# A change to a kernel

A Trainium2 kernel in raw Bass. Each change is traced through the code before it is run; then its result is given, and at the end why.

## The inputs

The reference program's inputs, by name, type and shape:

~~~text
L0_attn_x: float32 [8, 512, 128]
L0_attn_gamma: float32 [128]
L0_attn_beta: float32 [128]
L0_attn_w_ih: float32 [768, 128]
L0_attn_w_hh: float32 [768, 256]
L0_attn_b_ih: float32 [768]
L0_attn_b_hh: float32 [768]
L0_attn_w_out: float32 [128, 256]
L0_attn_b_out: float32 [128]
L0_ffn_gate_W: float32 [8, 128]
L0_ffn_gate_b: float32 [8]
L0_ffn_wi_W: float32 [512, 128]
L0_ffn_wi_b: float32 [512]
L0_ffn_wo_W: float32 [128, 512]
L0_ffn_wo_b: float32 [128]
L0_ffn_lora_A: float32 [8, 4, 128]
L0_ffn_lora_B: float32 [8, 512, 4]
L1_attn_W_in: float32 [1040, 128]
L1_attn_b_in: float32 [1040]
L1_attn_in_ln_w: float32 [128]
L1_attn_in_ln_b: float32 [128]
L1_attn_W_out: float32 [128, 256]
L1_attn_out_ln_w: float32 [128]
L1_attn_out_ln_b: float32 [128]
L1_attn_smear_factor: float32 [16]
L1_attn_log_scale: float32 [16]
L1_ffn_w_gate: int32 [384, 128]
L1_ffn_w_up: int32 [384, 128]
L1_ffn_w_down: int32 [128, 384]
~~~

## The kernel

This version passes the check below. Parts that the changes do not touch are left out, as marked.

~~~python
from contextlib import ExitStack
import concourse.bass as bass
from concourse import mybir
F32 = mybir.dt.float32
BF16 = mybir.dt.bfloat16
FP16 = mybir.dt.float16
I32 = mybir.dt.int32
U32 = mybir.dt.uint32
ALU = mybir.AluOpType
ACT = mybir.ActivationFunctionType
AX = mybir.AxisListType
P = 128
B, S, D = 8, 512, 128
NT = S // P
H = 256
# ... lines 16 to 18 left out
HEADS, DH = 16, 16
# ... lines 20 to 24 left out
U = 4
NSTEP = HC * B
class Signal:
    def __init__(self, sem, per=1, credit=0):
        self.sem, self.per, self.credit = sem, per, credit
    def value(self, eng, b, k=None):
        v = b * self.per + (self.credit + (self.per if k is None else k))
        return v if isinstance(v, int) else eng.snap(v)
    def before(self, eng, b):
        return self.value(eng, b, 0)
def build(nc, x_d, gamma_d, beta_d, w_ih_d, w_hh_d, b_ih_d, b_hh_d, w_out_d, b_out_d,
# ... lines 36 to 39 left out
    with top:
        def sb(ctx, name, shape, dt=F32):
            return ctx.enter_context(nc.sbuf_tensor(name, shape, dt))
        X = sb(top, "X", [P, B * NT, D])
        MV = sb(top, "MV", [P, B * NT, 2])
        R1 = sb(top, "R1", [P, B * NT])
        RR = sb(top, "RR", [P, B * NT])
# ... lines 47 to 50 left out
        wihT = sb(top, "wihT", [P, 3 * H])
# ... lines 52 to 78 left out
        S_gru = kscale[:, 2:3]
        bX = sb(top, "bX", [P, 6])
        PS = top.enter_context(nc.psum_tensor("PS", [P, 8, 512], F32))
        def signal(name, per=1, credit=0):
            return Signal(top.enter_context(nc.semaphore(name)), per, credit)
        passed = signal("passed").sem
        warmed = signal("tanh_table_loaded")
        def hold(eng, sem, value):
            eng.wait_ge(sem, value)
            eng.sem_inc(passed, 1)
        def x_moments(dve, s_t, m, st, mv, kept):
            with dve.Fori(0, B) as b:
                for t in range(NT):
                    dve.bn_stats(s_t[:, t, :], X[:, bass.ds(dve.snap(b * NT + t), 1), :].rearrange("p o d -> p (o d)")).then_inc(st.sem, 1)
# ... lines 93 to 96 left out
                dve.tensor_scalar(MV[:, bass.ds(dve.snap(b * NT), NT), :], m[:, :, :], 1.0, None, ALU.mult).then_inc(kept.sem, 1)
# ... lines 98 to 104 left out
        XI = sb(xi_scope, "XI", [P, S + 2 * U, 6, B])
        ctx = ExitStack()
        with ctx:
            staging = HS[:, :, :, :].rearrange("p s c b -> p (s c b)")
            taken = [0]
            def stage(shape, dt=F32):
# ... lines 111 to 113 left out
                at = staging[:, taken[0]:taken[0] + n]
                taken[0] += n
                at = at if dt == F32 else at.bitcast(dt)
                return at if len(shape) == 1 else at.rearrange("p (c k) -> p c k", c=shape[0])
# ... lines 118 to 139 left out
            YN = sb(ctx, "YN", [P, NT, D])
            YT = sb(ctx, "YT", [P, S])
# ... lines 142 to 160 left out
            yT_ps = signal("yT_ps", 1, 1)
            yT_ready = signal("yT_ready", 1, 1)
            xi_ps = signal("xi_ps", 6, 6)
            xi_v = signal("xi_by_vector", 3, 3)
            xi_a = signal("xi_by_scalar", 3, 3)
            gru_jobs = [(s_hh[:, c, kc * P:(kc + 1) * P], whhT[:, kc, c * P:(c + 1) * P], 0.25 if c >= 4 else 0.5)
                        for c in range(6) for kc in range(HC)]
            gru_jobs += [(s_ih[:, c, :], wihT[:, c * P:(c + 1) * P], 1.0) for c in range(6)]
# ... lines 169 to 183 left out
            def _(sp):
                sp.dma_start(s_hh, w_hh_d.rearrange("(c p) k -> p c k", p=P)).then_inc(loads_gru.sem, 16)
                sp.dma_start(s_ih, w_ih_d.rearrange("(c p) k -> p c k", p=P)).then_inc(loads_gru.sem, 16)
                for b in range(B):
                    sp.dma_start(X[:, b * NT:(b + 1) * NT, :],
# ... lines 189 to 205 left out
            def _(pool):
# ... lines 207 to 213 left out
                pool.memset(XI[:, S:, :, :], 0.0).then_inc(consts.sem, 1)
# ... lines 215 to 220 left out
                pool.tensor_copy(identb[:, :], ident[:, :]).then_inc(consts.sem, 1)
                pool.affine_select(out=sel8[:, :], in_=sel8[:, :], compare_op=ALU.is_ge, fill=0.0, base=DH - 1,
                                   pattern=[[-1, P]], channel_multiplier=DH).then_inc(consts.sem, 1)
                pool.wait_ge(loads_rest.sem, 16 * N_REST)
                pool.tensor_scalar(s_g[:, :, :], s_gi[:, :, :], 1.0 / 127.0, None, ALU.mult).then_inc(casts.sem, 1)
                pool.tensor_scalar(s_d[:, :], s_di[:, :], 1.0 / 127.0, None, ALU.mult).then_inc(casts.sem, 1)
                pool.wait_ge(mv_kept.sem, B)
                pool.tensor_scalar(rt[:, :], MV[:, :, 1], EPS, None, ALU.add).then_inc(pool_step, 1)
                pool.wait_ge(pool_step, 1)
                pool.tensor_tensor(R1[:, :], rt[:, :], half[:, :], ALU.pow).then_inc(pool_step, 1)
                pool.wait_ge(pool_step, 2)
                pool.tensor_tensor(rt[:, :], R1[:, :], R1[:, :], ALU.mult).then_inc(pool_step, 1)
                pool.wait_ge(pool_step, 3)
                pool.tensor_tensor(rt[:, :], rt[:, :], MV[:, :, 1], ALU.mult).then_inc(pool_step, 1)
                pool.wait_ge(pool_step, 4)
                pool.tensor_scalar(rt[:, :], rt[:, :], EPS, None, ALU.add).then_inc(pool_step, 1)
                pool.wait_ge(pool_step, 5)
                pool.tensor_tensor(rt[:, :], rt[:, :], half[:, :], ALU.pow).then_inc(pool_step, 1)
                pool.wait_ge(pool_step, 6)
                pool.tensor_tensor(RR[:, :], rt[:, :], R1[:, :], ALU.mult).then_inc(rstd.sem, 1)
            @block.tensor
            def _(pe):
                def turn(i):
                    src, dst, _ = alljobs[i]
                    k, m = src.shape[0], src.shape[1]
                    if i >= 8:
                        pe.wait_ge(kept.sem, i - 7)
                    pe.transpose(PS[0:m, i % 8, 0:k], src, ident[0:k, 0:k]).then_inc(turned.sem, 1)
                pe.wait_ge(consts.sem, 11)
                pe.wait_ge(loads_gru.sem, 32)
                for i in range(NG):
                    turn(i)
                pe.wait_ge(loads_rest.sem, 16 * N_REST)
                pe.wait_ge(casts.sem, 2)
                for i in range(NG, NJ):
                    turn(i)
                pe.wait_ge(kept.sem, NJ)
                pe.wait_ge(sc_v.sem, 1)
                pe.transpose(PS[0:1, 0, 0:P], mx[:, :], ident[:, :]).then_inc(sc_p.sem, 1)
                pe.wait_ge(sc_v.sem, 4)
                pe.matmul(PS[:, 1, 0:1], onesr[:, :], mrow[:, :], start=True, stop=True).then_inc(sc_p.sem, 1)
# ... lines 262 to 281 stand in the diff
                    act.dma_start(dst, src.rearrange("(c p) -> p c", c=c),
                                   allow_slow_non_contiguous=True).then_inc(loads_rest.sem, 16)
                def row(dst, src):
                    act.dma_start(dst, src.partition_broadcast(P)).then_inc(loads_rest.sem, 16)
                col(gam[:, :], gamma_d, 1)
                col(bet[:, :], beta_d, 1)
                col(bih[:, :], b_ih_d, 6)
                col(bhh[:, :], b_hh_d, 6)
                col(wib[:, :], wi_b_d, FC)
                col(bqk[:, :], b_in_d[0:2 * DE], 4)
                col(ilw[:, :], in_ln_w_d, 1)
                col(ilb[:, :], in_ln_b_d, 1)
                row(bout[:, :], b_out_d)
                row(gateb[:, :], gate_b_d)
                row(wob[:, :], wo_b_d)
                row(bvpy[:, :], b_in_d[2 * DE:])
                row(olw[:, :], out_ln_w_d)
                row(olb[:, :], out_ln_b_d)
                act.dma_start(hs8[:, 0:2], smear_d.rearrange("(c h) -> h c", c=2),
                               allow_slow_non_contiguous=True).then_inc(loads_rest.sem, 16)
                act.dma_start(hs8[:, 2:4], log_scale_d.rearrange("(c h) -> h c", c=2),
                               allow_slow_non_contiguous=True).then_inc(loads_rest.sem, 16)
                act.wait_ge(consts.sem, 11)
                act.activation(warm[:, :], half[:, 0:1], ACT.Tanh).then_inc(sc_a.sem, 1)
                act.wait_ge(loads_rest.sem, 16 * N_REST)
                act.activation(hs8[:, 4:6], hs8[:, 2:4], ACT.Exp, scale=-2.0).then_inc(sc_a.sem, 1)
                act.wait_ge(sc_a.sem, 2)
                act.activation(hs8[:, 2:4], hs8[:, 0:2], ACT.Exp, scale=-1.0).then_inc(sc_a.sem, 1)
                act.wait_ge(sc_a.sem, 3)
                act.activation(hs8[:, 0:2], hs8[:, 0:2], ACT.Exp).then_inc(sc_a.sem, 1)
                for s in (yT_ready, xi_a):
                    act.sem_inc(s.sem, s.credit)
                act.wait_ge(bx.sem, 1)
                with act.Fori(0, B) as b:
                    act.wait_ge(yT_ps.sem, yT_ps.value(act, b))
                    act.wait_ge(xi_ps.sem, xi_ps.before(act, b))
                    act.activation(YT[:, :], PS[:, 0, :], ACT.Identity, scale=gam[:, 0:1],
                                   bias=bet[:, 0:1]).then_inc(yT_ready.sem, 1)
                    for c in (0, 2, 4):
                        act.wait_ge(xi_ps.sem, xi_ps.value(act, b, c + 1))
                        act.activation(XI[:, 0:S, c, bass.ds(b, 1)].rearrange("p s o -> p (s o)"), PS[:, 1 + c, :], ACT.Identity,
                                       scale=S_gru, bias=bX[:, c:c + 1]).then_inc(xi_a.sem, 1)
            @block.vector
            def _(dve):
                dve.wait_ge(loads_x.sem, 16 * B)
                def keep(i):
                    src, dst, f = alljobs[i]
                    dve.wait_ge(turned.sem, i + 1)
                    dve.tensor_scalar(dst, PS[0:src.shape[1], i % 8, 0:src.shape[0]], f, None,
                                      ALU.mult).then_inc(kept.sem, 1)
                x_moments(dve, STb, MVb, stats, aggr, mv_kept)
                for i in range(NJ):
                    keep(i)
                dve.wait_ge(kept.sem, NJ)
                dve.tensor_reduce(mx[:, :], whhT[:, :, :].rearrange("p a b -> p (a b)"), AX.X, ALU.max,
                                  apply_absolute_value=True).then_inc(sc_v.sem, 1)
                dve.wait_ge(sc_p.sem, 1)
                dve.tensor_reduce(mrow[:, :], PS[0:1, 0, 0:P], AX.X, ALU.max).then_inc(sc_v.sem, 1)
                dve.wait_ge(sc_v.sem, 2)
                dve.tensor_scalar(mrow[:, :], mrow[:, :], 2.0 ** -60, None, ALU.max).then_inc(sc_v.sem, 1)
                dve.wait_ge(sc_v.sem, 3)
                dve.tensor_scalar(mrow[:, :].bitcast(I32), mrow[:, :].bitcast(I32), 0x7f800000, None,
                                  ALU.bitwise_and).then_inc(sc_v.sem, 1)
                dve.wait_ge(sc_p.sem, 2)
                dve.tensor_scalar(kscale[:, 0:1], PS[:, 1, 0:1], 2.0 ** -15, None, ALU.mult).then_inc(sc_v.sem, 1)
                dve.tensor_scalar(kscale[:, 1:2], PS[:, 1, 0:1], 2.0 ** -14, None, ALU.mult).then_inc(sc_v.sem, 1)
                dve.wait_ge(sc_v.sem, 6)
                dve.reciprocal(kscale[:, 2:3], kscale[:, 1:2]).then_inc(sc_v.sem, 1)
                dve.wait_ge(sc_a.sem, 4)
                dve.tensor_scalar(hs8[:, 0:4], hs8[:, 0:4], 1.0, None, ALU.add).then_inc(hv.sem, 1)
                dve.tensor_scalar(hs8[:, 4:6], hs8[:, 4:6], float(DH) ** -0.5, None, ALU.mult).then_inc(hv.sem, 1)
                dve.wait_ge(hv.sem, 2)
                dve.reciprocal(hs8[:, 0:4], hs8[:, 0:4]).then_inc(hv.sem, 1)
                dve.wait_ge(sc_p.sem, 3)
                dve.tensor_copy(qsc[:, :], PS[:, 2, 0:6]).then_inc(sc_v.sem, 1)
                dve.wait_ge(sc_v.sem, 8)
                flat = lambda w: w[:, :, :].rearrange("p a b -> p (a b)")
                dve.tensor_scalar(flat(whhT), flat(whhT), S_gru, None, ALU.mult).then_inc(sc_v.sem, 1)
                dve.wait_ge(sc_v.sem, 9)
                dve.tensor_copy(flat(W1), flat(whhT)).then_inc(sc_v.sem, 1)
                dve.wait_ge(sc_v.sem, 10)
                dve.tensor_tensor(flat(W2), flat(whhT), flat(W1), ALU.subtract).then_inc(sc_v.sem, 1)
                dve.tensor_tensor(bih[:, 0:4], bih[:, 0:4], bhh[:, 0:4], ALU.add).then_inc(sc_v.sem, 1)
                dve.wait_ge(sc_v.sem, 12)
                dve.tensor_scalar(bX[:, :], bih[:, :], S_gru, None, ALU.mult).then_inc(bx.sem, 1)
# ... lines 367 to 383 stand in the diff
            XS = sb(ctx, "XS", [P, 2, U, 6, B])
            HR = sb(ctx, "HR", [P, 2, U, NSTEP])
            G1 = sb(ctx, "G1", [P, HC, B], FP16)
            G2 = sb(ctx, "G2", [P, HC, B], FP16)
            tr = sb(ctx, "tr", [P, NSTEP])
            tz = sb(ctx, "tz", [P, NSTEP])
            u_ = sb(ctx, "u_", [P, NSTEP])
            v_ = sb(ctx, "v_", [P, NSTEP])
            n_ = sb(ctx, "n_", [P, NSTEP])
            zg = sb(ctx, "zg", [P, NSTEP])
            zn = sb(ctx, "zn", [P, NSTEP])
            warm = sb(ctx, "warm2", [P, 1])
            free = sb(ctx, "free", [P, 2])
            pR = PS[:, 0:2, :]
            pZ = PS[:, 2:4, :]
            pN = PS[:, 4:6, :]
            xs_in = [signal(f"xs_in{p}") for p in range(2)]
            hr_out = [signal(f"hr_out{p}") for p in range(2)]
            bh_start = signal("bh_start")
            bh_ready = signal("bh_ready")
            injected = signal("injected")
            r_ps = signal("r_ps")
            hn_tr = signal("hn_ps_and_tr")
            z_ps = signal("z_ps")
            tz_ready = signal("tz_ready")
            u_ready = signal("u_ready")
            v_ready = signal("v_ready")
            n_ready = signal("n_ready")
            zg_ready = signal("zg_ready")
            zn_ready = signal("zn_ready")
            g1_ready = signal("g1_ready")
            g_ready = signal("g_ready")
            g2_ready = signal("g2_ready")
            block = ctx.enter_context(nc.Block())
            @block.sync
            def _(sp):
                for p in range(2):
                    sp.dma_start(XS[:, p], XI[:, p * U:(p + 1) * U]).then_inc(xs_in[p].sem, 16)
                with sp.Fori(0, S // (2 * U)) as q:
                    for p in range(2):
                        sp.wait_ge(g_ready.sem, sp.snap(q * (2 * U) + U * (p + 1)))
                        at = sp.snap(q * (2 * U) + U * p)
                        sp.dma_start(HS[:, bass.ds(at, U)].rearrange("p u c b -> p u (c b)"),
                                     HR[:, p]).then_inc(hr_out[p].sem, 16)
                        sp.dma_start(XS[:, p], XI[:, bass.ds(sp.snap(q * (2 * U) + U * (p + 2)), U)]).then_inc(xs_in[p].sem, 16)
# ... lines 429 to 432 left out
            def _(pe):
# ... lines 434 to 436 left out
                def product(gate, p, k, mc, kc, W, G):
                    bank, g = gates[gate]
                    w = (HC * g + mc) * P
                    o = NSTEP * k + B * mc
                    return pe.matmul(bank[:, p, o:o + B], W[:, kc, w:w + P], G[:, kc, :],
                                     start=False, stop=True, skip_group_check=True)
# ... lines 443 to 450 left out
                with pe.Fori(0, S // (2 * U)) as q:
                    for p in range(2):
                        for k in range(U):
                            n = pe.snap(q * (2 * U) + (p * U + k + 1))
                            pe.wait_ge(g1_ready.sem, n)
                            for w in by_g1:
                                product("r", p, k, *w, G1)
                            for w in by_g1[:3]:
                                product("n", p, k, *w, G1)
                            pe.wait_ge(g2_ready.sem, n)
                            for w in by_g2:
                                last = product("r", p, k, *w, G2)
                            last.then_inc(r_ps.sem, 1)
                            for w in by_g1[3:]:
                                product("n", p, k, *w, G1)
                            for w in by_g2:
                                last = product("n", p, k, *w, G2)
                            last.then_inc(hn_tr.sem, 1)
                            for w in by_g1:
                                product("z", p, k, *w, G1)
                            for w in by_g2:
                                last = product("z", p, k, *w, G2)
                            last.then_inc(z_ps.sem, 1)
                            if k == 1:
                                pe.wait_ge(xs_in[1 - p].sem, pe.snap(q * 16 + 16 * (p + 1)))
# ... lines 476 to 478 left out
            def _(act):
# ... lines 480 to 484 left out
                with act.Fori(0, S // (2 * U)) as q:
                    for p in range(2):
                        for k in range(U):
                            n = act.snap(q * (2 * U) + (p * U + k + 1))
# ... lines 489 to 496 left out
            def _(dve):
# ... lines 498 to 501 left out
                dve.tensor_scalar(bhh[:, 4:6], bhh[:, 4:6], S_gru, 0.5, ALU.mult, ALU.mult).then_inc(bh_start.sem, 1)
# ... lines 503 to 509 left out
                def step(q, p, k):
                    n = dve.snap(q * (2 * U) + (p * U + k + 1))
                    n2 = dve.snap(q * (4 * U) + 2 * (p * U + k + 1))
# ... lines 513 to 529 left out
                with dve.Fori(0, S // (2 * U)) as q:
                    for p in range(2):
                        for k in range(U):
                            if k == 0:
                                dve.wait_ge(hr_out[p].sem, dve.snap(q * 16 + 16))
# ... lines 535 to 541 left out
        with ctx:
# ... lines 543 to 597 left out
            def pipeline(eng, early, both, late):
                early(0)
                with eng.Fori(0, B - 1) as b:
                    both(b, eng.snap(b + 1))
# ... lines 602 to 622 left out
            def _(pe):
                pe.sem_inc(gy.sem, gy.credit)
# ... lines 625 to 677 left out
            def _(act):
                act.activation(warm[:, :], half[:, 0:1], ACT.Tanh).then_inc(warmed.sem, 1)
                act.sem_inc(inter.sem, inter.credit)
                def states(b):
                    act.wait_ge(gy.sem, gy.before(act, b))
                    for c in range(HC):
                        one = slice(b, b + 1) if isinstance(b, int) else bass.ds(b, 1)
                        act.activation(HB[:, c, :], HS[:, :, c, one].rearrange("p s o -> p (s o)"),
# ... lines 686 to 705 left out
            def _(dve):
# ... lines 707 to 713 left out
                def normal(i, dst, src, b, done):
                    _, m, _, r_s = sets[i]
                    dve.wait_ge(rs[i].sem, rs[i].value(dve, b))
                    for t in range(NT):
                        dve.tensor_scalar(dst[:, t, :], src(t), m[:, t, 0:1], r_s[:, t:t + 1],
                                          ALU.subtract, ALU.mult).then_inc(done.sem, 1)
                def at(b, n, t=0):
                    return slice(b * NT + t, b * NT + t + n) if isinstance(b, int) else bass.ds(dve.snap(b * NT + t), n)
                def tiles(b):
                    return X[:, at(b, NT), :]
                def tile(b):
                    return lambda t: X[:, at(b, 1, t), :].rearrange("p o d -> p (o d)")
                def block_input(b):
                    for t in range(NT):
                        dve.tensor_scalar(X0[:, t, :], tile(b)(t), MV[:, at(b, 1, t), 0:1].rearrange("p o k -> p (o k)"),
                                          R1[:, at(b, 1, t)], ALU.subtract, ALU.mult).then_inc(x0.sem, 1)
# ... lines 730 to 780 left out
        KM, KF = 99, 102
        NG4 = HEADS // 4
        ctx = ExitStack()
        with ctx:
# ... lines 785 to 787 left out
            QS = sb(ctx, "QS", [KF, 2, HEADS, S], BF16)
            KS = sb(ctx, "KS", [KF, 2, HEADS, S], BF16)
# ... lines 790 to 835 left out
            acon = signal("att_consts")
            acon2 = signal("q_bias_ready")
# ... lines 838 to 892 left out
            def sequences(eng, project, maxima, rows_of_maxima, slot, output):
# ... lines 894 to 916 left out
                with eng.Fori(0, B // 2 - 1) as q:
                    for k in range(2):
                        body(eng.snap(q * 2 + (k + 1)), 1 - k, eng.snap(q * 2 + k), eng.snap(q * 2 + (k + 2)))
# ... lines 920 to 922 left out
                    output(B - 1, 1, s)
            def group_before(b, g, before):
                return (b, g - 1) if g else (before, NG4 - 1)
            @block.sync
            def _(sp):
                def project(b, p):
                    at = bass.ds(b, 1)
                    one = lambda ap: ap.rearrange("o a n -> (o a) n") if len(ap.shape) == 3 else ap.rearrange("o s a n -> (o s) a n")
                    def head_rows(dram, s):
                        return one(dram[at])[s, :, :].rearrange("(h d) n -> d h n", d=DH)
                    for n, (parts, dram, stack, order, out) in enumerate(
                            ((PQ, qd, QS, (0, 0, 0, 1, 1, 2), q_out), (PK, kd, KS, (0, 1, 2, 0, 1, 0), k_out))):
                        for c in range(2):
                            sp.wait_ge(part3.sem, part3.value(sp, b, 2 * n + c + 1))
                            sp.dma_start(one(dram[at])[:, c * P:(c + 1) * P, :].rearrange("s p n -> p s n"),
                                         parts[:, c, :, :]).then_inc(out.sem, 16)
                        sp.wait_ge(out.sem, out.value(sp, b))
                        for r, part in enumerate(order):
                            sp.dma_start(stack[r * DH:(r + 1) * DH, p, :, :], head_rows(dram, part)).then_inc(stack_in.sem, 16)
                    sp.wait_ge(kaT.sem, kaT.value(sp, b))
                    sp.dma_start(one(ad[at]), KAT[:, :]).then_inc(a_out.sem, 16)
                    sp.wait_ge(a_out.sem, a_out.value(sp, b))
                    sp.dma_start(KS[96:KF, p, :, :], one(ad[at]).rearrange("(h r) n -> r h n", r=6)).then_inc(stack_in.sem, 16)
                with sp.Fori(0, B // 2) as q:
                    for p in range(2):
                        project(sp.snap(q * 2 + p), p)
            @block.gpsimd
            def _(pool):
                pool.memset(tri[:, :], 1.0).then_inc(acon.sem, 1)
                pool.memset(ones[:, :], 1.0).then_inc(acon.sem, 1)
                pool.memset(maskU[:, :], 0.0).then_inc(acon.sem, 1)
                pool.memset(maskL[:, :], 0.0).then_inc(acon.sem, 1)
                pool.memset(VV[:, :, :, :, DH:32], 0.0).then_inc(acon.sem, 1)
                pool.memset(KA[:, :, :, :], 1.0).then_inc(acon.sem, 1)
                pool.memset(QA[:, :, :, :], 1.0).then_inc(acon.sem, 1)
                pool.wait_ge(acon.sem, 7)
                pool.memset(VV[:, :, :, :, DH:DH + 1], 1.0).then_inc(acon.sem, 1)
                pool.affine_select(out=tri[:, :], in_=tri[:, :], compare_op=ALU.is_ge, fill=0.0, base=0,
                                   pattern=[[1, P]], channel_multiplier=-1).then_inc(acon.sem, 1)
                pool.affine_select(out=maskU[:, :], in_=maskU[:, :], compare_op=ALU.is_ge, fill=NEG_BIG, base=0,
# ... lines 963 to 968 stand in the diff
                pool.tensor_tensor(R1[:, :], rta[:, :], half[:, :], ALU.pow).then_inc(arst.sem, 1)
                pool.wait_ge(arst.sem, 2)
                pool.tensor_tensor(rta[:, :], R1[:, :], R1[:, :], ALU.mult).then_inc(arst.sem, 1)
                pool.wait_ge(arst.sem, 3)
                pool.tensor_tensor(rta[:, :], rta[:, :], MV[:, :, 1], ALU.mult).then_inc(arst.sem, 1)
                pool.wait_ge(arst.sem, 4)
                pool.tensor_scalar(rta[:, :], rta[:, :], EPS, None, ALU.add).then_inc(arst.sem, 1)
                pool.wait_ge(arst.sem, 5)
                pool.tensor_tensor(rta[:, :], rta[:, :], half[:, :], ALU.pow).then_inc(arst.sem, 1)
                pool.wait_ge(arst.sem, 6)
                pool.tensor_tensor(RR[:, :], rta[:, :], R1[:, :], ALU.mult).then_inc(arst.sem, 1)
                def attend(b):
                    for i in range(2):
                        _, m, r_t, r_s = sets[i]
                        pool.wait_ge(mv[i].sem, mv[i].value(pool, b))
                        layer_norm_scale(pool, m, r_t, r_s, rs[i], b, 0)
                with pool.Fori(0, B) as b:
# ... lines 986 to 993 stand in the diff
                        for t in range(NT):
                            last = pe.transpose(p_a[:, t * P:(t + 1) * P], XN[:, t, :], ident[:, :])
                        last.then_inc(xnT_ps.sem, 1)
                    if s == 1:
                        pe.wait_ge(xnT.sem, xnT.value(pe, b))
                        p_y = p_b[:, 0:NT * HEADS].rearrange("p (t h) -> p t h", t=NT)
                        for t in range(NT):
                            last = pe.matmul(p_y[:, t, :], XT[:, t * P:(t + 1) * P], winT[:, 4 * DE:], start=True, stop=True)
                        last.then_inc(y_ps.sem, 1)
                    for c in {1: (0,), 3: (1,), 4: (2, 3)}.get(s, ()):
                        if c == 1:
                            pe.wait_ge(yb.sem, yb.value(pe, b))
                        if c >= 2:
                            pe.wait_ge(qk.sem, qk.value(pe, b, c - 1))
                        if c == 2:
                            wait_output(b)
                        pe.matmul(PS[:, 6 + c % 2, :], winT[:, c * P:(c + 1) * P], XT[:, :],
                                  start=True, stop=True).then_inc(qk_ps.sem, 1)
                    for t in {5: (0, 1), 6: (2, 3)}.get(s, ()):
                        if t < 2:
                            pe.wait_ge(qk.sem, qk.value(pe, b, t + 3))
                        else:
                            pe.wait_ge(pb.sem, pb.value(pe, b, t - 1))
                        pe.matmul(PS[:, 6 + t % 2, :], XT[:, t * P:(t + 1) * P], winT[:, 2 * DE:4 * DE],
                                  start=True, stop=True).then_inc(vp_ps.sem, 1)
                    if s == 7:
                        pe.wait_ge(pb.sem, pb.value(pe, b, NT - 1))
                        pe.wait_ge(sg.sem, sg.value(pe, b))
                        p_p = p_a[:, 0:NT * HEADS].rearrange("p (t h) -> p t h", t=NT)
                        for t in range(NT):
                            for i in range(t + 1):
                                last = pe.matmul(p_p[:, t, :], (tri if i == t else ones)[:, :], SG[:, i, :],
                                                 start=(i == 0), stop=(i == t))
                        last.then_inc(pos_ps.sem, 1)
                    if s == 8:
                        pe.wait_ge(pb.sem, pb.value(pe, b))
                        pe.wait_ge(ka.sem, ka.value(pe, b))
                        p_k = p_b.bitcast(BF16)[0:HEADS * 6, 0:S]
                        for t in range(NT):
                            last = pe.transpose(p_k[:, t * P:(t + 1) * P], KA[:, t, :, :].rearrange("p h r -> p (h r)"), identb[:, :])
                        last.then_inc(kaT_ps.sem, 1)
                def wait_output(b):
                    if not isinstance(b, int):
                        pe.wait_ge(t_kept.sem, pe.snap(b - 1))
                    elif b >= 2:
                        pe.wait_ge(t_kept.sem, b - 1)
                def score_for_max(b, p, g, it, i):
                    n = (it + 1) * P
                    u, h = 4 * it + i, 4 * g + i
                    if not (isinstance(b, int) and b == 0) or 16 * g + u >= 2:
                        pe.wait_ge(mx_.sem, mx_.value(pe, b, 16 * g + u - 1))
                    pe.matmul(p_x[:, i % 2, 0:n], QS[0:KM, p, h, it * P:(it + 1) * P], KS[0:KM, p, h, 0:n], start=True, stop=False)
# ... lines 1046 to 1064 left out
                def slot(b, p, g, j, more, it, before):
# ... lines 1066 to 1068 left out
                    if not (isinstance(b, int) and b == B):
# ... lines 1070 to 1074 left out
                        for i in range(4):
                            u, h = 4 * j + i, 4 * g + i
                            if u >= 2:
                                pe.wait_ge(ex.sem, ex.value(pe, b, 16 * g + u - 1))
                            pe.matmul(p_e[:, i % 2, 0:n], KS[0:KF, p, h, j * P:(j + 1) * P],
                                      QS[0:KF, p, h, j * P:S], start=True, stop=False)
                            pe.matmul(p_e[:, i % 2, 0:P], identb[:, :], maskL[:, :], start=False, stop=True).then_inc(e_ps.sem, 1)
                            if more:
                                score_for_max(*more, it, i)
                        if j >= 1:
                            if j == 1:
                                o = group_before(b, g, before)
                                if o[0] is not None:
                                    pe.wait_ge(o_kept.sem, o_kept.value(pe, o[0], o[1] + 1))
                            times_v(b, p, g, j - 1)
                    if j == 1:
                        o = group_before(b, g, before)
                        if o[0] is not None:
                            pe.wait_ge(o_kept.sem, o_kept.value(pe, o[0], o[1] + 1))
                            for t in range(NT):
                                last = pe.transpose(p_m[:, t * P:(t + 1) * P], OT[:, t * P:(t + 1) * P], ident[:, :])
                            last.then_inc(oT_ps.sem, 1)
                    if j == 3:
                        o = group_before(b, g, before)
                        if o[0] is not None:
                            pe.wait_ge(on.sem, on.value(pe, o[0], o[1] + 1))
                def output(b, p, s):
                    if s == 2:
                        pe.wait_ge(gated.sem, gated.value(pe, b))
                        for c in range(2):
                            for t in range(NT):
                                last = pe.transpose(PS[:, 6 + c, t * P:(t + 1) * P],
                                                    ON[:, t, 8 * c:8 * c + 8, :].rearrange("p h d -> p (h d)"), ident[:, :])
                            last.then_inc(gT_ps.sem, 1)
                    if s == 3:
                        pe.wait_ge(gT.sem, gT.value(pe, b))
                        p_w = p_a.rearrange("p (t d) -> p t d", t=NT)
                        for t in range(NT):
                            for c in range(2):
                                last = pe.matmul(p_w[:, t, :], GT[:, c, t * P:(t + 1) * P], waoT[:, c, :], start=(c == 0), stop=(c == 1))
                        last.then_inc(w_ps.sem, 1)
                sequences(pe, project, maxima, rows_of_maxima, slot, output)
# ... lines 1117 to 1123 stand in the diff
                        act.activation(XT[:, :], p_a, ACT.Identity, scale=ilw[:, 0:1], bias=ilb[:, 0:1]).then_inc(xnT.sem, 1)
                    for c in {1: (0,), 3: (1,), 4: (2, 3)}.get(s, ()):
                        act.wait_ge(qk_ps.sem, qk_ps.value(act, b, c + 1))
                        if c < 2:
                            act.activation(QF[:, c, :], PS[:, 6 + c, :], ACT.Identity, scale=qsc[:, 4 + c:5 + c],
                                           bias=bqs[:, c:c + 1]).then_inc(qk.sem, 1)
                        else:
                            act.activation(KF_[:, c - 2, :], PS[:, 4 + c, :], ACT.Identity, bias=bqk[:, c:c + 1]).then_inc(qk.sem, 1)
                    if s == 3:
                        act.wait_ge(yb.sem, yb.value(act, b))
                        act.activation(SG[:, :, :], YB[:, :, :], ACT.Tanh, scale=0.5).then_inc(th.sem, 1)
                    if s == 4:
                        act.wait_ge(k_out.sem, k_out.before(act, b))
                    for i in {4: (0, 1), 5: (2, 3)}.get(s, ()):
                        src, dst = (QF, PQ) if i < 2 else (KK, PK)
                        if i < 2:
                            act.wait_ge(qk.sem, qk.value(act, b, i + 1))
                        else:
                            act.wait_ge(kk2.sem, kk2.value(act, b, i - 1))
                        act.activation(dst[:, i % 2, 0, :], src[:, i % 2, :], ACT.Copy).then_inc(part1.sem, 1)
                    for t in {5: (0, 1), 6: (2, 3)}.get(s, ()):
                        act.wait_ge(pb.sem, pb.value(act, b, t + 1))
                        act.activation(TH[:, t % 2, :], PB[:, t % 2, :], ACT.Tanh, scale=0.5).then_inc(pth.sem, 1)
                    if s == 8:
                        act.wait_ge(kaT_ps.sem, kaT_ps.value(act, b))
                        act.activation(KAT[:, :], p_b.bitcast(BF16)[0:HEADS * 6, 0:S], ACT.Copy).then_inc(kaT.sem, 1)
                def rows_of_maxima(b, p, g):
                    act.wait_ge(m_ps.sem, m_ps.value(act, b, g + 1))
                    for i in range(4):
                        act.activation(QS[96:KF, p, 4 * g + i, :], p_m.bitcast(BF16)[32 * i:32 * i + 6, 0:S],
                                       ACT.Copy).then_inc(m_in.sem, 1)
                def maxima(b, p, g, it):
                    pass
                def slot(b, p, g, j, more, it, before):
                    if isinstance(b, int) and b == B:
                        return
                    if j == NT:
                        act.wait_ge(o_ps.sem, o_ps.value(act, b, g + 1))
                        act.activation(OT[:, :], p_o, ACT.Copy).then_inc(o_kept.sem, 1)
                        return
                    n = S - j * P
                    for i in range(4):
                        act.wait_ge(e_ps.sem, e_ps.value(act, b, 16 * g + 4 * j + i + 1))
                        act.activation(PT[:, j % 2, i, 0:n], p_e[:, i % 2, 0:n], ACT.Exp).then_inc(ex.sem, 1)
                def output(b, p, s):
                    if s == 2:
                        for c in range(2):
                            act.wait_ge(gT_ps.sem, gT_ps.value(act, b, c + 1))
                            act.activation(GT[:, c, :], PS[:, 6 + c, :], ACT.Copy).then_inc(gT.sem, 1)
# ... lines 1173 to 1179 stand in the diff
                def project(b, p, s):
                    if s == 0:
                        for t in range(NT):
                            if isinstance(b, int):
                                at = slice(b * NT + t, b * NT + t + 1)
                            else:
                                at = bass.ds(dve.snap(b * NT + t), 1)
                            dve.tensor_scalar(XN[:, t, :], X[:, at, :].rearrange("p o d -> p (o d)"),
                                              MV[:, at, 0:1].rearrange("p o k -> p (o k)"), RR[:, at],
                                              ALU.subtract, ALU.mult).then_inc(xn.sem, 1)
                    if s == 1:
                        dve.wait_ge(y_ps.sem, y_ps.value(dve, b))
                        dve.tensor_tensor(YB[:, :, :], p_b[:, 0:NT * HEADS].rearrange("p (t h) -> p t h", t=NT),
                                          bvpy[:, 2 * DE:].unsqueeze(1).to_broadcast([P, NT, HEADS]), ALU.add).then_inc(yb.sem, 1)
                    if s == 4:
                        dve.wait_ge(th.sem, th.value(dve, b))
                        dve.tensor_scalar(SG[:, :, :], SG[:, :, :], 0.5, 0.5, ALU.mult, ALU.add).then_inc(sg.sem, 1)
                    for c in {5: (0, 1)}.get(s, ()):
                        dve.wait_ge(qk.sem, qk.value(dve, b, 3 + c))
                        dve.tensor_scalar(KK[:, c, :], KF_[:, c, :], qsc[:, c:c + 1], None, ALU.mult).then_inc(kk1.sem, 1)
                        dve.wait_ge(kk1.sem, kk1.value(dve, b, c + 1))
                        dve.scalar_tensor_tensor(KK[:, c, 1:S], KF_[:, c, 0:S - 1], qsc[:, 2 + c:3 + c], KK[:, c, 1:S],
                                                 ALU.mult, ALU.add).then_inc(kk2.sem, 1)
                    for t in {6: (0, 1), 7: (2, 3)}.get(s, ()):
                        dve.wait_ge(pth.sem, pth.value(dve, b, t + 1))
                        dve.scalar_tensor_tensor(SP[:, p, t, :], TH[:, t % 2, :], 1.0, PB[:, t % 2, :], ALU.add, ALU.mult).then_inc(sp_.sem, 1)
                    for t in {5: (0, 1), 6: (2, 3)}.get(s, ()):
                        if t >= 2:
                            dve.wait_ge(sp_.sem, sp_.value(dve, b, t - 1))
                        dve.wait_ge(vp_ps.sem, vp_ps.value(dve, b, t + 1))
                        bank = PS[:, 6 + t % 2, :]
                        dve.tensor_tensor(VV[:, p, t, :, 0:DH], bank[:, 0:DE].rearrange("p (h d) -> p h d", d=DH),
                                          bvpy[:, 0:DE].rearrange("p (h d) -> p h d", d=DH), ALU.add)
                        dve.tensor_tensor(PB[:, t % 2, :], bank[:, DE:], bvpy[:, DE:2 * DE], ALU.add).then_inc(pb.sem, 1)
                    for i in {5: (0,), 6: (1,), 7: (2,), 8: (3,)}.get(s, ()):
                        src, dst = (QF, PQ) if i < 2 else (KK, PK)
                        c = i % 2
                        if i >= 2:
                            dve.wait_ge(part3.sem, part3.value(dve, b, i - 1))
                        dve.wait_ge(part1.sem, part1.value(dve, b, i + 1))
# ... lines 1220 to 1234 left out
                def maxima(b, p, g, it):
                    n = (it + 1) * P
                    for i in range(4):
                        dve.wait_ge(s_ps.sem, s_ps.value(dve, b, 16 * g + 4 * it + i + 1))
                        dve.tensor_reduce(MX[:, i, it:it + 1], p_x[:, i % 2, 0:n], AX.X, ALU.max,
# ... lines 1240 to 1272 left out
                def normal(i, dst, src, b, done):
                    _, m, _, r_s = sets[i]
                    dve.wait_ge(rs[i].sem, rs[i].value(dve, b))
                    for t in range(NT):
                        dve.tensor_scalar(dst[:, t, :], src[:, t, :], m[:, t, 0:1], r_s[:, t:t + 1],
                                          ALU.subtract, ALU.mult).then_inc(done.sem, 1)
                    dve.wait_ge(done.sem, done.value(dve, b))
                def output(b, p, s):
# ... lines 1281 to 1296 left out
                    if s == 10:
                        normal(1, T, N1, b, n2)
                        x = X[:, b * NT:(b + 1) * NT, :] if isinstance(b, int) else X[:, bass.ds(dve.snap(b * NT), NT), :]
# ... lines 1300 to 1302 left out
        with ctx:
# ... lines 1304 to 1331 left out
            def pipeline(eng, early, both, late):
                early(0)
                with eng.Fori(0, B - 1) as b:
                    both(b, eng.snap(b + 1))
                late(B - 1)
            @block.sync
            def _(sp):
                for b in range(B):
                    sp.wait_ge(x4.sem, b + 1)
                    sp.dma_start(out_d[b].rearrange("(t p) d -> p t d", p=P), X[:, b * NT:(b + 1) * NT, :]).then_inc(stored.sem, 16)
# ... lines 1342 to 1397 left out
            def _(dve):
# ... lines 1399 to 1405 left out
                def normal(i, dst, src, b, done):
                    _, m, _, r_s = sets[i]
                    dve.wait_ge(rs[i].sem, rs[i].value(dve, b))
                    for t in range(NT):
                        dve.tensor_scalar(dst[:, t, :], src(t), m[:, t, 0:1], r_s[:, t:t + 1],
                                          ALU.subtract, ALU.mult).then_inc(done.sem, 1)
                def at(b, n, t=0):
                    return slice(b * NT + t, b * NT + t + n) if isinstance(b, int) else bass.ds(dve.snap(b * NT + t), n)
                def tiles(b):
                    return X[:, at(b, NT), :]
                def tile(b):
                    return lambda t: X[:, at(b, 1, t), :].rearrange("p o d -> p (o d)")
                def early_moments(b):
                    moments(0, tile(b), b)
                def early_normal(b):
                    if not isinstance(b, int):
# ... lines 1422 to 1470 left out
~~~

## The check

Each version is built for the chip and then run in the instruction-level simulator with its race detector on. The run must end, and the outputs must be finite and agree with the reference within bounds. A version can fail by a data race, a semaphore race, a deadlock, NaN or inf, wrong values, a read of memory that it has not written, or a refusal by the build. The simulator fills memory that was never written with NaN and refuses most reads of bytes that still belong to an earlier tile.

## Change 1, to the kernel above

~~~diff
--- before.py
+++ after.py
@@ -262,20 +262,28 @@
                 pe.wait_ge(hv.sem, 3)
                 pe.matmul(PS[:, 2, 0:6], sel8[:, :], hs8[:, :], start=True, stop=True).then_inc(sc_p.sem, 1)
                 pe.wait_ge(sc_v.sem, 12)
-                for s in (yT_ps, xi_ps):
-                    pe.sem_inc(s.sem, s.credit)
-                with pe.Fori(0, B) as b:
+                pe.sem_inc(yT_ps.sem, yT_ps.credit)
+                pe.sem_inc(xi_ps.sem, xi_ps.credit)
+                def turn_y(b):
                     pe.wait_ge(y_ready.sem, y_ready.value(pe, b))
                     pe.wait_ge(yT_ready.sem, yT_ready.before(pe, b))
                     for t in range(NT):
                         last = pe.transpose(PS[:, 0, t * P:(t + 1) * P], YN[:, t, :], ident[:, :])
                     last.then_inc(yT_ps.sem, 1)
-                    pe.wait_ge(yT_ready.sem, yT_ready.value(pe, b))
+                def product(b, c):
+                    if c == 0:
+                        pe.wait_ge(yT_ready.sem, yT_ready.value(pe, b))
+                    done = xi_v if c % 2 else xi_a
+                    pe.wait_ge(done.sem, b * 3 + (c // 2 + 1) if isinstance(b, int) else pe.snap(b * 3 + (c // 2 + 1)))
+                    pe.matmul(PS[:, 1 + c, :], wihT[:, c * P:(c + 1) * P], YT[:, :], start=True, stop=True).then_inc(xi_ps.sem, 1)
+                turn_y(0)
+                with pe.Fori(0, B - 1) as b:
                     for c in range(6):
-                        s, k = (xi_v, c // 2) if c % 2 else (xi_a, c // 2)
-                        pe.wait_ge(s.sem, pe.snap(b * 3 + (k + 1)))
-                        pe.matmul(PS[:, 1 + c, :], wihT[:, c * P:(c + 1) * P], YT[:, :],
-                                  start=True, stop=True).then_inc(xi_ps.sem, 1)
+                        product(b, c)
+                        if c == 2:
+                            turn_y(pe.snap(b + 1))
+                for c in range(6):
+                    product(B - 1, c)
             @block.scalar
             def _(act):
                 def col(dst, src, c):
@@ -367,17 +375,24 @@
                 dve.wait_ge(rstd.sem, 1)
                 dve.wait_ge(bx.sem, 1)
                 dve.sem_inc(xi_v.sem, xi_v.credit)
-                with dve.Fori(0, B) as b:
+                def normal_y(b):
                     dve.wait_ge(yT_ps.sem, yT_ps.before(dve, b))
                     for t in range(NT):
-                        i = dve.snap(b * NT + t)
-                        dve.tensor_scalar(YN[:, t, :], X[:, bass.ds(i, 1), :].rearrange("p o d -> p (o d)"),
-                                          MV[:, bass.ds(i, 1), 0:1].rearrange("p o k -> p (o k)"), RR[:, bass.ds(i, 1)],
+                        at = slice(b * NT + t, b * NT + t + 1) if isinstance(b, int) else bass.ds(dve.snap(b * NT + t), 1)
+                        dve.tensor_scalar(YN[:, t, :], X[:, at, :].rearrange("p o d -> p (o d)"),
+                                          MV[:, at, 0:1].rearrange("p o k -> p (o k)"), RR[:, at],
                                           ALU.subtract, ALU.mult).then_inc(y_ready.sem, 1)
+                def keep_products(b):
                     for c in (1, 3, 5):
                         dve.wait_ge(xi_ps.sem, xi_ps.value(dve, b, c + 1))
-                        dve.tensor_scalar(XI[:, 0:S, c, bass.ds(b, 1)].rearrange("p s o -> p (s o)"), PS[:, 1 + c, :], S_gru,
+                        one = slice(b, b + 1) if isinstance(b, int) else bass.ds(b, 1)
+                        dve.tensor_scalar(XI[:, 0:S, c, one].rearrange("p s o -> p (s o)"), PS[:, 1 + c, :], S_gru,
                                           bX[:, c:c + 1], ALU.mult, ALU.add).then_inc(xi_v.sem, 1)
+                normal_y(0)
+                with dve.Fori(0, B - 1) as b:
+                    normal_y(dve.snap(b + 1))
+                    keep_products(b)
+                keep_products(B - 1)
         ctx = ExitStack()
         with ctx:
             bh = sb(ctx, "bh", [P, U, NSTEP])
@@ -963,6 +978,9 @@
                                    pattern=[[-1, P]], channel_multiplier=1).then_inc(acon.sem, 1)
                 pool.affine_select(out=maskL[:, :], in_=maskL[:, :], compare_op=ALU.is_ge, fill=NEG_BIG, base=0,
                                    pattern=[[1, P]], channel_multiplier=-1).then_inc(acon.sem, 1)
+                pool.wait_ge(acon.sem, 11)
+                pool.memset(QS[96:KF, :, :, :], 1.0).then_inc(acon.sem, 1)
+                pool.wait_ge(acon.sem, 12)
                 pool.wait_ge(amv_kept.sem, B)
                 pool.tensor_scalar(rta[:, :], MV[:, :, 1], EPS, None, ALU.add).then_inc(arst.sem, 1)
                 pool.wait_ge(arst.sem, 1)
@@ -986,8 +1004,7 @@
                     attend(b)
             @block.tensor
             def _(pe):
-                pe.wait_ge(acon.sem, 11)
-                pe.wait_ge(acon2.sem, 2)
+                pe.wait_ge(acon.sem, 12)
                 def project(b, p, s):
                     if s == 0:
                         pe.wait_ge(xn.sem, xn.value(pe, b))
@@ -1117,7 +1134,7 @@
             @block.scalar
             def _(act):
                 act.activation(warm[:, :], half[:, 0:1], ACT.Tanh).then_inc(warmed.sem, 1)
-                act.wait_ge(acon2.sem, 2)
+                act.wait_ge(acon2.sem, 1)
                 def project(b, p, s):
                     if s == 0:
                         act.wait_ge(xnT_ps.sem, xnT_ps.value(act, b))
@@ -1173,7 +1190,6 @@
                 sequences(act, project, maxima, rows_of_maxima, slot, output)
             @block.vector
             def _(dve):
-                dve.memset(QS[96:KF, :, :, :], 1.0).then_inc(acon2.sem, 1)
                 dve.tensor_tensor(bqs[:, :], bqk[:, 0:2], qsc[:, 4:6], ALU.mult).then_inc(acon2.sem, 1)
                 x_moments(dve, STa, MVa, astats, aaggr, amv_kept)
                 dve.wait_ge(arst.sem, 7)
~~~

### Trace

1. The diff, hunk by hunk.
 - PE, GRU input: the single loop over b becomes `turn_y(0)`, seven trips of `product(b, 0..2)`, `turn_y(b+1)`, `product(b, 3..5)`, then six products for B-1. It touches PS banks 0 to 6, YN, YT, y_ready, yT_ready, yT_ps, xi_ps, xi_v and xi_a.
 - DVE, same block: `normal_y(0)`, seven trips of `normal_y(b+1)`, `keep_products(b)`, then `keep_products(B - 1)`. It touches YN, XI and the semaphores y_ready, yT_ps, xi_ps and xi_v.
 - Pool, attention: a wait for acon 11, a memset of `QS[96:KF]` and a wait for acon 12.
 - PE, attention: waits acon 12 instead of acon 11 and acon2 2.
 - ACT: waits acon2 1 instead of 2.
 - DVE: the QS memset is removed; the bqs product remains as the only printed acon2 increment.

2. Credits. `yT_ps` and `yT_ready` have per 1, credit 1, so before(b) = b+1 and value(b) = b+2. `xi_ps` has per 6, credit 6: before(b) = 6b+6, value(b, k) = 6b+6+k. `xi_v` and `xi_a` start at 3. PE adds the credits for yT_ps and xi_ps, ACT those for yT_ready and xi_a, and DVE the one for xi_v, each before its loop. The two written-out PE `sem_inc` lines equal the old for loop.

3. Can `turn_y(b+1)` overwrite bank 0 while ACT still reads b from it? It waits `yT_ready.before(pe, b)`: at argument 1 that is 2, which is credit 1 plus ACT's completed YT write for b=0. The increment hangs on the activation that reads bank 0, and the Trainium skill's PSUM page says that engine-attached updates fire on completion. At argument 4 the wait is 5, meaning ACT did 0 to 3. At argument 7 it is 8, meaning ACT did 0 to 6. Bank 0 is free each time.

4. Can ACT overwrite YT with b+1 while products 3 to 5 of b still stream it, now that yT_ps arrives early? ACT waits `xi_ps.before(act, b)`: for trip 1 that is 12, which is credit 6 plus all six products of b=0. For trip 7 it is 48, products of 0 to 6 all complete. That unchanged line protects YT.

5. Does each product read the right YT? `product(b, 0)` waits `yT_ready.value`: 2 at b=0, 5 at b=3, 9 at b=7. Products 1 and 2 follow on the same queue. Products 3 to 5 follow `turn_y(b+1)`, which writes bank 0 only, and step 4 keeps YT in place.

6. Output banks. `product(b, c)` waits 3b + c//2 + 1. At b=0 that is 1, 2, 3, covered by credit. At b=1, c=5 it is 6, meaning the third DVE keep of b=0. At b=7, c=4 it is 24 of xi_a, meaning 21 ACT evacuations, those of b=0 to 6. ACT reads banks 1, 3, 5 and DVE banks 2, 4, 6, so these two engines do not meet in a bank. The conditional expression parses as int for b=7 and as a snap otherwise.

7. YN reuse: `normal_y(b+1)` waits `yT_ps.before`: at argument 1 that is 2, so `turn_y(0)` has completed its four transposes; the increment is on the last, and matmuls complete in program order. At argument 7 it is 8, meaning turns 0 to 6. `normal_y(0)` waits 1, the credit. The declaration of y_ready is left out; DVE adds four per trip in order as before, and cannot run past the next trip because of that yT_ps wait.

8. Is there a cycle? PE at `turn_y(b+1)` needs `normal_y(b+1)`, which on DVE follows `keep_products(b-1)`. That needs `product(b-1, 5)`, already behind PE at that point. `keep_products(b)` needs products 1, 3, 5 of b; 3 and 5 come after `turn_y(b+1)`, whose YN DVE wrote before entering the keep. ACT evacuation 4 of b needs `product(b, 4)`, whose own wait is on xi_a of b-1, and which stands behind `turn_y(b+1)` and `product(b, 3)` on PE's queue. For b=0: DVE `normal_y(0)`, PE turn 0, ACT YT(0), DVE `normal_y(1)`, PE products 0 to 2, turn 1, products 3 to 5. The tail: PE products of 7, ACT trip 7, `keep_products(7)`. All advance.

9. Counts: turns 1+7 = 8, products 42+6 = 48, normals 1+7, keeps 7+1. ACT's `Fori(0, B)` waits yT_ps up to 9 = 1+8, and xi_ps up to 6·7+6+5 = 53 of 54. They agree. Each semaphore has one incrementing engine after its credit, and a wait on yT_ps at b+2 cannot be overtaken by turn b+1, which needs ACT's answer first.

10. Operands: with an int, `at` is a one-wide slice, so X gives [P, D], `MV[:, at, 0:1]` and `RR[:, at]` give [P, 1], as the ds form does. `one` for XI is likewise one wide. XI and bX reads are unchanged.

11. Acon count: seven memsets, then the VV ones column (8), tri (9), maskU (10), maskL (11). Pool waits 11, the QS memset makes 12, and Pool waits 12. Only Pool increments it in the printed lines, and an older wait of 11 elsewhere would still be met.

12. Is the memset legal? `QS[96:KF]` is six bf16 partitions in SBUF from 96, two slots of 16 by 512. The Trainium skill's GPSIMD page lists memset among that engine's operations. SP writes QS rows 0 to 95 (six parts of DH=16), disjoint from it.

13. Who reads rows 96 to 101 first? PE's `score_for_max` reads `QS[0:KM]`, rows 96 to 98 included. PE waits acon 12 before everything, so the ones have landed.

14. ACT also writes those rows: `QS[96:KF, p, 4 * g + i, :]` in `rows_of_maxima`. The old wait acon2 2 ordered that after the DVE memset; the new acon2 1 covers only bqs. Can ACT pass Pool? It first executes `act.wait_ge(m_ps.sem, ...)`, and m_ps comes from PE work that lies behind `pe.wait_ge(acon.sem, 12)`. The line that increments m_ps is left out, but its name and the `p_m` read make it PE's. Pool memset, PE, ACT is a chain, so the two writes are ordered.

15. PE losing acon2: it never reads bqs in the printed lines. ACT reads `bqs` as bias and waits 1, which is exactly DVE's bqs product, now the first acon2 increment. Nothing else was carried by the removed wait.

16. Pool waits: the memset depends on acon only, before amv_kept, which DVE delivers from `x_moments` without needing Pool's memset. No cycle arises.

17. The riskiest new access is ACT's overwrite of the memset rows, closed by m_ps behind PE's acon 12; next is `turn_y(b+1)` in the middle of the products, closed by `yT_ready.before` and `xi_ps.before`. No fault remains in the printed lines; the forecast is a pass.

Verdict before the run: it passes the check (chance of passing: 90 in 100).

### Result

The version passed the check.

## Why change 1 passed

A near version failed with a data race:

~~~text
RaceCondition: Serialization hazard (Pool instruction with Q7 core 0 writing SBUF partitions 96-111 then Pool instruction with Q7 core 6 writing SBUF partitions 96-111): the earlier instruction is Pool instruction #117 and engine Pool is only synchronized with Pool instructions through #116 when the current instruction issues; two Q7 cores both reading, or both writing, the same 16 SBUF partitions at the same time can corrupt data and hang the Pool engine (seen on trn2 hardware). Make the Pool engine wait for the earlier instruction's completion before it issues the current one.
Earlier instruction:
[cut]
~~~

From that version to this one:

~~~diff
--- before.py
+++ after.py
@@ -981,4 +981,5 @@
                 pool.wait_ge(acon.sem, 11)
                 pool.memset(QS[96:KF, :, :, :], 1.0).then_inc(acon.sem, 1)
+                pool.wait_ge(acon.sem, 12)
                 pool.wait_ge(amv_kept.sem, B)
                 pool.tensor_scalar(rta[:, :], MV[:, :, 1], EPS, None, ALU.add).then_inc(arst.sem, 1)
~~~

The place where this could most easily have broken is the memset that moved to Pool: `pool.memset(QS[96:KF, :, :, :], 1.0).then_inc(acon.sem, 1)`. Its operand starts at partition 96. In a Pool compute instruction the Q7 cores are counted from the operand's start partition, so core 0 writes the six partitions 96 to 101. The next Pool compute instruction is `pool.tensor_scalar(rta[:, :], MV[:, :, 1], EPS, None, ALU.add)`. If `rta` starts at partition 0, as the message implies, its partitions 96 to 111 belong to core 6.

The two write different tensors, yet two different cores write the same 16 SBUF partitions. The near version lacks `pool.wait_ge(acon.sem, 12)`. Its message names exactly this: core 0 then core 6 on partitions 96-111, with Pool synchronized only through #116 while the memset is likely #117. The wait on `amv_kept` does not help, because it counts DVE's moments and says nothing about the memset. The wait for 12, which the memset's own completion supplies, orders the pair.

The wait for 11 before the memset likewise lets the earlier Pool selects finish first. The rule comes from the message; the GPSIMD page adds that consecutive Pool instructions are no barrier between cores.

The two pipelined loops hold by `yT_ready.before` for bank 0, `xi_ps.before` for YT, `yT_ps.before` for YN, and the waits on `xi_v` and `xi_a` for banks 1 to 6.

On a chip. No chip run of this version is shown, and a pass in the simulator leaves that open.

The trace in hindsight. The forecast was right. No single step decided it; steps 3 to 9 close the loops and 13 to 15 the QS rows. 

The trace missed one risk: step 11 records that Pool waits 12, and step 16 looks only for a cycle, so neither tests which Q7 cores write partitions 96 to 111 before and after the memset. Step 17 names ACT's overwrite as riskiest, while the near version shows the Pool neighbour was.

Step 7 rested on the left-out declaration of `y_ready`, and step 14 on a left-out increment of `m_ps`, taken from its name. The pass is consistent with both and settles those doubts for the simulator.

To carry over. When an instruction moves to Pool with an operand that starts at a partition other than 0, count its Q7 cores from that start and check that Pool has a wait for completion or an explicit drain between it and each other Pool instruction, neighbouring or not, in which a different core reads the same 16 partitions that it reads, or writes the same 16 partitions that it writes.
